# DLRM forward pass: embedding lookup, pairwise dot products, three-layer MLP

A Trainium2 kernel in raw Bass, and a series of changes to it. Each change is traced through the code, then its result is given.

The batch is handled as 16 tiles of 128 rows, in four blocks of four tiles. Pool gathers most embedding rows by indirect DMA into a ten-slot ring `rows_in`, and PE transposes them through `turn_ps`. The first `HOT_TABLES[n]` of the 1000-row tables of block n are instead picked by one-hot matmuls against a high and a low half held in SBUF, split from rows that SP stages in `h1`. PE forms the pairwise products per tile, while Vector and Scalar move results between PSUM and SBUF for the three layers of each group. PE, Vector and Scalar walk the same lists of pieces from `at_first`, `between` and `at_start_of`, and counting semaphores order the engines and the buffer reuse.

## The inputs

The reference program's inputs, by name, type and shape:

~~~text
r_dense_features: float32 [2048, 128]
ids: int32 [2048, 26]
tbl_0: float32 [1000, 128]
tbl_1: float32 [12500, 128]
tbl_2: float32 [1250, 128]
tbl_3: float32 [125000, 128]
tbl_4: float32 [1250, 128]
tbl_5: float32 [1250, 128]
tbl_6: float32 [1250, 128]
tbl_7: float32 [1000, 128]
tbl_8: float32 [1000, 128]
tbl_9: float32 [12500, 128]
tbl_10: float32 [1000, 128]
tbl_11: float32 [1250, 128]
tbl_12: float32 [1250, 128]
tbl_13: float32 [1250, 128]
tbl_14: float32 [1250, 128]
tbl_15: float32 [1000, 128]
tbl_16: float32 [1250, 128]
tbl_17: float32 [12500, 128]
tbl_18: float32 [12500, 128]
tbl_19: float32 [1250, 128]
tbl_20: float32 [1250, 128]
tbl_21: float32 [1250, 128]
tbl_22: float32 [1000, 128]
tbl_23: float32 [1000, 128]
tbl_24: float32 [1250, 128]
tbl_25: float32 [1250, 128]
W_top1: float32 [607, 512]
b_top1: float32 [512]
W_top2: float32 [512, 256]
b_top2: float32 [256]
W_top3: float32 [256, 1]
~~~

## The kernel

This version passes the check below.

~~~python
from contextlib import ExitStack
import concourse.bass as bass
from concourse import mybir
F32 = mybir.dt.float32
F32R = mybir.dt.float32r
I32 = mybir.dt.int32
ALU = mybir.AluOpType
ACT = mybir.ActivationFunctionType
P = 128
D = 128
QUAD = 32
J = P // QUAD
BANK = 512
BLOCK = 4
E_RING = 10
X_SLOTS = 2
HOT_RING = 4
GATHER_GROUP = 4
HOT_TABLES = [5, 7, 7, 7]
ONE_HOT_ROWS = 1000
ALONE = 0
GROUPS = [4, 4, 4, 4]
def runs(positions):
    out = []
    for i, x in enumerate(positions):
        if out and x == out[-1][1] + out[-1][2]:
            out[-1][2] += 1
        else:
            out.append([i, x, 1])
    return out
def dlrm_kernel(nc, dense, ids, id_columns, tables, w1, b1, w2, b2, w3, out):
    B = dense.shape[0]
    TILES = B // P
    F = len(tables)
    V = F + 1
    PAIRS = V * (V - 1) // 2
    N1, N2 = w2.shape
    M1, M2 = N1 // P, N2 // P
    CH = 3
    PC = PAIRS // CH
    assert PC * CH == PAIRS and PC <= P and sum(GROUPS) == TILES and B == P * TILES
    hot = [f for f in range(F) if tables[f].shape[0] == ONE_HOT_ROWS]
    KR = 125
    KC = ONE_HOT_ROWS // KR
    NH = max(HOT_TABLES)
    BLOCKS = TILES // BLOCK
    assert len(hot) >= NH and len(HOT_TABLES) == BLOCKS
    units = [(n, i) for n in range(BLOCKS) for i in range(HOT_TABLES[n])]
    units_to = [sum(HOT_TABLES[:n]) for n in range(BLOCKS + 1)]
    UNITS = len(units)
    first_unit = [units.index(next(x for x in units if x[1] == i)) for i in range(NH)]
    members = []
    for t in range(TILES):
        arrive = [0] + [f + 1 for f in range(F) if f not in hot[:HOT_TABLES[t // BLOCK]]]
        members.append([arrive[g:g + GATHER_GROUP] for g in range(0, len(arrive), GATHER_GROUP)])
    group_at = [sum(len(m) for m in members[:t]) for t in range(TILES)]
    ring_rows = [0] * E_RING
    gathers_by = []
    for k, m in enumerate(m for tile in members for m in tile):
        ring_rows[k % E_RING] += len(m) - (0 in m)
        gathers_by.append(ring_rows[k % E_RING])
    XW = P * V
    PAD = QUAD - V
    first_pair = [g * (V - 1) - g * (g - 1) // 2 for g in range(V)]
    g_first = [sum(GROUPS[:g]) for g in range(len(GROUPS))]
    g_last = [g_first[g] + GROUPS[g] - 1 for g in range(len(GROUPS))]
    group_of = [g for g, w in enumerate(GROUPS) for _ in range(w)]
    STEPS = UNITS * KC
    def steps_before(t):
        n, k = divmod(t, BLOCK)
        here, then = units_to[min(n + 1, BLOCKS)] * KC, units_to[min(n + 2, BLOCKS)] * KC
        return here + (then - here) * k // BLOCK
    BURSTS = 4
    FILLS = [range(r, min(r + J, V - 1)) for r in range(0, V - 1, J)]
    rows_of = lambda g: [("rows", g, r) for r in FILLS]
    pairs_of = lambda g: [("pairs", g, c) for c in range(CH)]
    layer1_of = lambda g: [("layer1", g, m) for m in range(M1)]
    layer2_of = lambda g: [("layer2", g, m) for m in range(M2)]
    layer3_of = lambda g: [("layer3", g, 0)]
    after = {(t, i): [] for t in range(TILES) for i in range(BURSTS)}
    before = {t: [] for t in range(TILES + 1)}
    for g, e in enumerate(g_last):
        left = TILES - 1 - e
        if left >= 4:
            after[e + 1, 0] += rows_of(g)[:4]
            after[e + 1, 1] += rows_of(g)[4:]
            after[e + 1, 2] += pairs_of(g)[:1]
            after[e + 1, 3] += pairs_of(g)[1:]
            if left > 4:
                places = [(e + 2, 0), (e + 2, 2), (e + 3, 0), (e + 3, 2), (e + 4, 0), (e + 4, 2), (e + 5, 3)]
            else:
                places = [(e + 2, 0), (e + 2, 1), (e + 2, 2), (e + 2, 3), (e + 3, 1), (e + 3, 2), (e + 3, 3)]
            for place, part in zip(places, layer1_of(g) + layer2_of(g) + layer3_of(g)):
                after[place].append(part)
        else:
            before[e + 1] += rows_of(g) + pairs_of(g) + layer1_of(g) + layer2_of(g) + layer3_of(g)
    def mixed(picks, others):
        out = []
        for n, piece in enumerate(others):
            out += picks[len(picks) * n // len(others):len(picks) * (n + 1) // len(others)] + [piece]
        return out if others else list(picks)
    def steps_after(t, i):
        s0, s1 = steps_before(t), steps_before(t + 1)
        return min(s1, s0 - (-(s1 - s0) // BURSTS) * (i + 1))
    def between(t, i):
        picks = [("pick", t, s) for s in range(steps_after(t, i - 1), steps_after(t, i))]
        turns = [("turn", t + 1, g) for g in range(2 * i, 2 * i + 2)
                 if t + 1 < TILES - ALONE and g < len(members[t + 1])]
        return mixed(picks, turns + after[t, i])
    def at_first():
        out = []
        for s in range(steps_before(0)):
            out.append(("pick", 0, s))
            out += [("turn", 0, g) for g in range(len(members[0]))
                    if s + 1 == steps_before(0) * (4 * len(members[0]) + 6 * (g + 1)) // (10 * len(members[0]))]
        return out
    def at_start_of(t):
        return before[t] + [("turn", t, g) for g in range(len(members[t]) if TILES - ALONE <= t < TILES else 0)]
    use_at = {}
    for t in range(TILES + 1):
        for piece in before[t] + [x for i in range(BURSTS) for x in after.get((t, i), [])]:
            use_at[piece] = len(use_at)
    ctx = ExitStack()
    with ctx:
        def sb(name, shape, dt=F32):
            return ctx.enter_context(nc.sbuf_tensor(name, shape, dt))
        def sem(name):
            return ctx.enter_context(nc.semaphore(name))
        ident = sb("ident", [P, P])
        ids_sb = sb("ids_sb", [P, TILES * F], I32)
        row_of_i = sb("row_of_i", [P, KC], I32)
        row_of = sb("row_of", [P, KC])
        rows_in = sb("rows_in", [P, E_RING, GATHER_GROUP, D])
        vecs = sb("vecs", [P, X_SLOTS, XW + PAD])
        tab_hi = sb("tab_hi", [P, NH, KC, D], F32R)
        tab_lo = sb("tab_lo", [P, NH, KC, D], F32R)
        id_rows = sb("id_rows", [P, 2, BANK], I32)
        hots = sb("hots", [P, HOT_RING, BANK], F32R)
        picked = sb("picked", [P, 2, NH, BANK])
        gram = sb("gram", [P, V - 1, BLOCK, QUAD])
        pairs_row = sb("pairs_row", [P, J, PAIRS])
        pairs_col = sb("pairs_col", [P, CH, BLOCK, J, QUAD])
        dense_col = sb("dense_col", [P, 2, BLOCK, P])
        w1_dense = sb("w1_dense", [P, 2, N1])
        w1_pairs = sb("w1_pairs", [P, CH, N1])
        w2_sb = sb("w2_sb", [P, M1, N2])
        w3_sb = sb("w3_sb", [P, M2])
        b1_sb = sb("b1_sb", [P, M1])
        b2_sb = sb("b2_sb", [P, M2])
        h1 = sb("h1", [P, M1, BANK])
        h2 = sb("h2", [P, M2, BANK])
        y_sb = sb("y_sb", [P, TILES])
        stage = [h1[:, 2 * s:2 * s + 2, :].rearrange("p a n -> p (a n)")[0:KR, 0:KC * D] for s in range(2)]
        turn_ps = ctx.enter_context(nc.psum_tensor("turn_ps", [P, BANK], F32))
        gram_ps = [ctx.enter_context(nc.psum_tensor(f"gram_ps{i}", [P, BANK], F32)) for i in range(2)]
        mlp_ps = [ctx.enter_context(nc.psum_tensor(f"mlp_ps{i}", [P, BANK], F32)) for i in range(2)]
        pick_ps = [ctx.enter_context(nc.psum_tensor(f"pick_ps{i}", [P, BANK], F32)) for i in range(2)]
        ids_ps = ctx.enter_context(nc.psum_tensor("ids_ps", [P, BANK], F32))
        ids_landed = sem("ids_landed")
        landed = [sem(f"landed{s}") for s in range(E_RING)]
        dense_landed = [sem(f"dense_landed{s}") for s in range(2)]
        table_landed = [sem(f"table_landed{s}") for s in range(2)]
        id_rows_landed = [sem(f"id_rows_landed{s}") for s in range(2)]
        weights_landed = sem("weights_landed")
        ident_ready = sem("ident_ready")
        row_of_made = sem("row_of_made")
        row_of_ready = sem("row_of_ready")
        pads_zero = sem("pads_zero")
        w1_added = sem("w1_added")
        table_hi = sem("table_hi")
        table_lo = sem("table_lo")
        turned = sem("turned")
        turn_taken = sem("turn_taken")
        vecs_ready = sem("vecs_ready")
        ids_shown = sem("ids_shown")
        hot_made = sem("hot_made")
        hot_used = sem("hot_used")
        pick_taken = sem("pick_taken")
        gram_done = sem("gram_done")
        gram_taken = sem("gram_taken")
        bank_full = [sem(f"bank_full{i}") for i in range(2)]
        bank_taken = [sem(f"bank_taken{i}") for i in range(2)]
        y_stored = sem("y_stored")
        WEIGHT_LOADS = 2 + CH + 4
        block = ctx.enter_context(nc.Block())
        def wait_taken(eng, number):
            eng.wait_ge(bank_taken[number % 2], number // 2 + 1)
        def slot_vecs(t):
            return vecs[:, t % X_SLOTS, 0:XW].rearrange("p (s v) -> p s v", v=V)
        def unit_ids(u):
            n, i = units[u]
            return id_columns[hot[i]:hot[i] + 1, n * BANK:(n + 1) * BANK].to_broadcast([P, BANK])
        def units_shown(t):
            return min(UNITS, -(-min(STEPS, steps_before(t + 1) + HOT_RING) // KC))
        @block.sync
        def _(sp):
            sp.dma_start(ids_sb[:, :], ids.rearrange("(p t) f -> p (t f)", t=TILES)).then_inc(ids_landed, 16)
            def load_dense(t):
                k = group_at[t]
                if k >= E_RING:
                    sp.wait_ge(turned, k - E_RING + 1)
                sp.dma_start(rows_in[:, k % E_RING, 0, :],
                             dense.rearrange("(p t) d -> t p d", t=TILES)[t]).then_inc(dense_landed[t % 2], 16)
            def load_ids(u):
                if u >= 2:
                    sp.wait_ge(ids_shown, u - 1)
                sp.dma_start(id_rows[:, u % 2, :], unit_ids(u)).then_inc(id_rows_landed[u % 2], 16)
            def load_table(i):
                if i >= 2:
                    sp.wait_ge(table_lo, i - 1)
                sp.dma_start(stage[i % 2], tables[hot[i]].rearrange("(p c) d -> p (c d)", c=KC)
                             ).then_inc(table_landed[i % 2], 16)
            def load_unit(u):
                for i in range(NH):
                    if first_unit[i] == u + 1:
                        load_table(i)
                load_ids(u)
            load_table(0)
            load_unit(0)
            load_unit(1)
            load_dense(0)
            load_dense(1)
            sp.dma_start(w1_dense[:, 0, :], w1[0:D, :]).then_inc(weights_landed, 16)
            sp.dma_start(w1_dense[:, 1, :], w1[D + PAIRS:2 * D + PAIRS, :]).then_inc(weights_landed, 16)
            for c in range(CH):
                sp.dma_start(w1_pairs[0:PC, c, :], w1[D + c * PC:D + (c + 1) * PC, :]).then_inc(weights_landed, 16)
            sp.dma_start(w2_sb[:, :, :], w2.rearrange("(k p) n -> p k n", p=P)).then_inc(weights_landed, 16)
            sp.dma_start(w3_sb[:, :], w3.rearrange("(k p) n -> p (k n)", p=P),
                         allow_slow_non_contiguous=True).then_inc(weights_landed, 16)
            sp.dma_start(b1_sb[:, :], b1.rearrange("(k p) -> p k", p=P),
                         allow_slow_non_contiguous=True).then_inc(weights_landed, 16)
            sp.dma_start(b2_sb[:, :], b2.rearrange("(k p) -> p k", p=P),
                         allow_slow_non_contiguous=True).then_inc(weights_landed, 16)
            for u in range(2, units_to[1]):
                load_unit(u)
            u = units_to[1]
            for t in range(TILES):
                while u < units_shown(t):
                    load_unit(u)
                    u += 1
                if t + 2 < TILES:
                    load_dense(t + 2)
            wait_taken(sp, use_at["layer3", len(GROUPS) - 1, 0])
            sp.dma_start(out.rearrange("(p t) n -> p (t n)", t=TILES), y_sb[:, :]).then_inc(y_stored, 16)
            sp.wait_ge(y_stored, 16)
        @block.gpsimd
        def _(pool):
            nc.gpsimd.memset(ident[:, :], 0.0).then_inc(row_of_made, 1)
            pool.wait_ge(row_of_made, 1)
            nc.gpsimd.affine_select(out=ident[:, :], in_=ident[:, :], compare_op=ALU.not_equal, fill=1.0, base=0,
                                    pattern=[[-1, P]], channel_multiplier=1).then_inc(ident_ready, 1)
            nc.gpsimd.iota(row_of_i[:, :], [[1, KC]], base=0, channel_multiplier=KC).then_inc(row_of_made, 1)
            pool.wait_ge(ids_landed, 16)
            for t in range(TILES):
                for g, group in enumerate(members[t]):
                    k = group_at[t] + g
                    if k >= E_RING:
                        pool.wait_ge(turned, k - E_RING + 1)
                    for i, pos in enumerate(group):
                        if pos == 0:
                            continue
                        f = pos - 1
                        nc.gpsimd.indirect_dma_start(
                            rows_in[:, k % E_RING, i, :], None, tables[f],
                            bass.IndirectOffsetOnAxis(ap=ids_sb[:, t * F + f:t * F + f + 1], axis=0),
                        ).then_inc(landed[k % E_RING], 16)
        @block.tensor
        def _(pe):
            def take_bank(number):
                if number >= 2:
                    wait_taken(pe, number - 2)
                return number % 2
            def turn(t, g):
                k = group_at[t] + g
                pe.wait_ge(landed[k % E_RING], 16 * gathers_by[k])
                if g == 0:
                    pe.wait_ge(dense_landed[t % 2], 16 * (t // 2 + 1))
                if k >= 1:
                    pe.wait_ge(turn_taken, k)
                for i in range(len(members[t][g])):
                    mm = nc.tensor.transpose(turn_ps[:, i * P:(i + 1) * P],
                                             rows_in[:, k % E_RING, i, :], ident[:, :])
                mm.then_inc(turned, 1)
            def pick(s):
                u, c = divmod(s, KC)
                i = units[u][1]
                if u == first_unit[i] and c == 0:
                    pe.wait_ge(table_lo, i + 1)
                    pe.wait_ge(table_hi, i + 1)
                if c == 0 and u >= 2:
                    pe.wait_ge(pick_taken, u - 1)
                pe.wait_ge(hot_made, s + 1)
                nc.tensor.matmul(pick_ps[u % 2][:, :], tab_hi[0:KR, i, c, :], hots[0:KR, s % HOT_RING, :],
                                 start=(c == 0), stop=False)
                nc.tensor.matmul(pick_ps[u % 2][:, :], tab_lo[0:KR, i, c, :], hots[0:KR, s % HOT_RING, :],
                                 start=False, stop=(c == KC - 1)).then_inc(hot_used, 1)
            def products(t, i):
                flat = vecs[:, t % X_SLOTS, :]
                h, q0 = divmod(i * QUAD // BURSTS, QUAD // 2)
                if i == 0:
                    pe.wait_ge(vecs_ready, t + 1)
                if t >= 1 and q0 == 0:
                    pe.wait_ge(gram_taken, 2 * (t - 1) + h + 1)
                for q in range(q0, q0 + QUAD // BURSTS):
                    for j in range(J):
                        s = QUAD * j + QUAD // 2 * h + q
                        mm = nc.tensor.matmul(gram_ps[h][QUAD * j:QUAD * (j + 1), q * V:(q + 1) * V],
                                              flat[:, s * V:s * V + QUAD], flat[:, s * V:(s + 1) * V],
                                              start=True, stop=True)
                if q == QUAD // 2 - 1:
                    mm.then_inc(gram_done, 1)
            def rows(g, fill):
                w = GROUPS[g] * QUAD
                if fill[0] == 0:
                    pe.wait_ge(gram_taken, 2 * (g_last[g] + 1))
                b = take_bank(use_at["rows", g, fill])
                for i, f in enumerate(fill):
                    mm = nc.tensor.transpose(mlp_ps[b][0:w, i * P:(i + 1) * P],
                                             gram[:, f, 0:GROUPS[g], :].rearrange("p k q -> p (k q)"), ident[:, :])
                mm.then_inc(bank_full[b], 1)
            def pairs(g, c):
                w = GROUPS[g] * QUAD
                if c == 0:
                    wait_taken(pe, use_at["rows", g, FILLS[-1]])
                b = take_bank(use_at["pairs", g, c])
                for j in range(J):
                    mm = nc.tensor.transpose(mlp_ps[b][0:PC, j * w:(j + 1) * w],
                                             pairs_row[0:w, j, c * PC:(c + 1) * PC], ident[0:w, 0:w])
                mm.then_inc(bank_full[b], 1)
            def layer1(g, m):
                n = GROUPS[g] * P
                if g == 0 and m == 0:
                    pe.wait_ge(w1_added, 1)
                    pe.wait_ge(weights_landed, 16 * WEIGHT_LOADS)
                if m == 0:
                    pe.wait_ge(vecs_ready, g_last[g] + 1)
                    wait_taken(pe, use_at["pairs", g, CH - 1])
                b = take_bank(use_at["layer1", g, m])
                nc.tensor.matmul(mlp_ps[b][:, 0:n], w1_dense[:, 0, m * P:(m + 1) * P],
                                 dense_col[:, g % 2, 0:GROUPS[g], :].rearrange("p k s -> p (k s)"),
                                 start=True, stop=False)
                for c in range(CH):
                    mm = nc.tensor.matmul(
                        mlp_ps[b][:, 0:n], w1_pairs[0:PC, c, m * P:(m + 1) * P],
                        pairs_col[0:PC, c, 0:GROUPS[g], :, :].rearrange("p k j q -> p (k j q)"),
                        start=False, stop=(c == CH - 1))
                mm.then_inc(bank_full[b], 1)
            def layer2(g, m):
                n = GROUPS[g] * P
                b = take_bank(use_at["layer2", g, m])
                for k in range(M1):
                    wait_taken(pe, use_at["layer1", g, k])
                    mm = nc.tensor.matmul(mlp_ps[b][:, 0:n], w2_sb[:, k, m * P:(m + 1) * P], h1[:, k, 0:n],
                                          start=(k == 0), stop=(k == M1 - 1))
                mm.then_inc(bank_full[b], 1)
            def layer3(g, _):
                b = take_bank(use_at["layer3", g, 0])
                for m in range(M2):
                    wait_taken(pe, use_at["layer2", g, m])
                for k in range(GROUPS[g]):
                    for m in range(M2):
                        mm = nc.tensor.matmul(mlp_ps[b][:, k:k + 1], h2[:, m, k * P:(k + 1) * P], w3_sb[:, m:m + 1],
                                              start=(m == 0), stop=(m == M2 - 1))
                mm.then_inc(bank_full[b], 1)
            share = {"pick": lambda t, s: pick(s), "turn": turn, "rows": rows, "pairs": pairs, "layer1": layer1,
                     "layer2": layer2, "layer3": layer3}
            pe.wait_ge(ident_ready, 1)
            pe.wait_ge(pads_zero, X_SLOTS)
            for name, x, y in at_first():
                share[name](x, y)
            for t in range(TILES):
                for name, x, y in at_start_of(t):
                    share[name](x, y)
                for i in range(BURSTS):
                    products(t, i)
                    for name, x, y in between(t, i):
                        share[name](x, y)
            for name, x, y in at_start_of(TILES):
                share[name](x, y)
        @block.vector
        def _(dve):
            def bank_ready(number):
                dve.wait_ge(bank_full[number % 2], number // 2 + 1)
                return number % 2
            def low_half(i):
                dve.wait_ge(table_landed[i % 2], 16 * (i // 2 + 1))
                dve.wait_ge(table_hi, i + 1)
                nc.vector.tensor_tensor(tab_lo[0:KR, i, :, :].rearrange("p c d -> p (c d)"), stage[i % 2],
                                        tab_hi[0:KR, i, :, :].rearrange("p c d -> p (c d)"),
                                        ALU.subtract).then_inc(table_lo, 1)
            def hot(s):
                u, c = divmod(s, KC)
                if c == 0:
                    for i in range(NH):
                        if first_unit[i] == u + 1:
                            low_half(i)
                    dve.wait_ge(ids_shown, u + 1)
                if s >= HOT_RING:
                    dve.wait_ge(hot_used, s - HOT_RING + 1)
                nc.vector.tensor_scalar(hots[0:KR, s % HOT_RING, :], ids_ps[0:KR, :], row_of[0:KR, c:c + 1], None,
                                        ALU.is_equal).then_inc(hot_made, 1)
            def take_products(t, h):
                g = group_of[t]
                k = t - g_first[g]
                dve.wait_ge(gram_done, 2 * t + h + 1)
                nc.vector.tensor_copy(
                    gram[:, :, k, QUAD // 2 * h:QUAD // 2 * (h + 1)].rearrange("p g q -> p q g"),
                    gram_ps[h][:, 0:QUAD // 2 * V].rearrange("p (q g) -> p q g", g=V)[:, :, 0:V - 1],
                ).then_inc(gram_taken, 1)
            def rows(g, fill):
                w = GROUPS[g] * QUAD
                b = bank_ready(use_at["rows", g, fill])
                for i, f in enumerate(fill):
                    src = mlp_ps[b][0:w, i * P:(i + 1) * P].rearrange("p (j v) -> p j v", j=J)
                    op = nc.vector.tensor_copy(
                        pairs_row[0:w, :, first_pair[f]:first_pair[f] + V - 1 - f], src[:, :, f + 1:V])
                op.then_inc(bank_taken[b], 1)
            def pairs(g, c):
                w = GROUPS[g]
                b = bank_ready(use_at["pairs", g, c])
                nc.vector.tensor_copy(
                    pairs_col[0:PC, c, 0:w, :, :].rearrange("p k j q -> p j k q"),
                    mlp_ps[b][0:PC, 0:J * w * QUAD].rearrange("p (j k q) -> p j k q", j=J, q=QUAD),
                ).then_inc(bank_taken[b], 1)
            def pick(t, s):
                if s + HOT_RING < STEPS:
                    hot(s + HOT_RING)
            share = {"pick": pick, "rows": rows, "pairs": pairs}
            def do_share(pieces):
                for name, x, y in pieces:
                    if name in share:
                        share[name](x, y)
            for s in range(X_SLOTS):
                nc.vector.memset(vecs[:, s, XW:XW + PAD], 0.0).then_inc(pads_zero, 1)
            dve.wait_ge(row_of_made, 2)
            nc.vector.tensor_copy(row_of[:, :], row_of_i[:, :]).then_inc(row_of_ready, 1)
            dve.wait_ge(row_of_ready, 1)
            low_half(0)
            for s in range(HOT_RING):
                hot(s)
            do_share(at_first())
            dve.wait_ge(weights_landed, 16 * WEIGHT_LOADS)
            nc.vector.tensor_tensor(w1_dense[:, 0, :], w1_dense[:, 0, :], w1_dense[:, 1, :],
                                    ALU.add).then_inc(w1_added, 1)
            for t in range(TILES):
                do_share(at_start_of(t))
                for i in range(BURSTS):
                    do_share(between(t, i))
                    if (i + 1) % (BURSTS // 2) == 0:
                        take_products(t, i // (BURSTS // 2))
            do_share(at_start_of(TILES))
        @block.scalar
        def _(act):
            def high_half(i):
                act.wait_ge(table_landed[i % 2], 16 * (i // 2 + 1))
                nc.scalar.copy(tab_hi[0:KR, i, :, :].rearrange("p c d -> p (c d)"), stage[i % 2]).then_inc(table_hi, 1)
            def show_ids(u):
                for i in range(NH):
                    if first_unit[i] == u + 1:
                        high_half(i)
                act.wait_ge(id_rows_landed[u % 2], 16 * (u // 2 + 1))
                if u >= 1:
                    act.wait_ge(hot_made, KC * u)
                nc.scalar.copy(ids_ps[:, :], id_rows[:, u % 2, :]).then_inc(ids_shown, 1)
            def take_pick(u):
                n, i = units[u]
                act.wait_ge(hot_used, KC * (u + 1))
                if n >= 2:
                    act.wait_ge(vecs_ready, BLOCK * (n - 1))
                nc.scalar.copy(picked[:, n % 2, i, :], pick_ps[u % 2][:, :]).then_inc(pick_taken, 1)
            def pick(t, s):
                ahead = s + HOT_RING
                if ahead % KC == 0 and ahead < STEPS:
                    show_ids(ahead // KC)
                if s % KC == KC - 1:
                    take_pick(s // KC)
            def take_turned(t, g):
                g_of, slot = group_of[t], slot_vecs(t)
                if t >= X_SLOTS and g == 0:
                    act.wait_ge(gram_done, 2 * (t - X_SLOTS + 1))
                act.wait_ge(turned, group_at[t] + g + 1)
                if g == 0:
                    nc.scalar.copy(dense_col[:, g_of % 2, t - g_first[g_of], :], turn_ps[:, 0:P])
                for i, pos, n in runs(members[t][g]):
                    op = nc.scalar.copy(slot[:, :, pos:pos + n].rearrange("p s v -> p v s"),
                                        turn_ps[:, i * P:(i + n) * P].rearrange("p (v s) -> p v s", v=n))
                op.then_inc(turn_taken, 1)
            def place_picked(t, which):
                n, k = divmod(t, BLOCK)
                if not which:
                    return
                act.wait_ge(pick_taken, units_to[n] + which[-1] + 1)
                for i, pos, m in runs([hot[i] + 1 for i in which]):
                    i += which[0]
                    op = nc.scalar.copy(slot_vecs(t)[:, :, pos:pos + m].rearrange("p s v -> p v s"),
                                        picked[:, n % 2, i:i + m, k * P:(k + 1) * P])
                if which[-1] == HOT_TABLES[n] - 1:
                    op.then_inc(vecs_ready, 1)
            def bank_ready(number):
                act.wait_ge(bank_full[number % 2], number // 2 + 1)
                return number % 2
            def layer1(g, m):
                n = GROUPS[g] * P
                if g == 0 and m == 0:
                    act.wait_ge(table_lo, NH)
                    act.wait_ge(weights_landed, 16 * WEIGHT_LOADS)
                b = bank_ready(use_at["layer1", g, m])
                nc.scalar.activation(h1[:, m, 0:n], mlp_ps[b][:, 0:n], ACT.Relu,
                                     bias=b1_sb[:, m:m + 1]).then_inc(bank_taken[b], 1)
            def layer2(g, m):
                n = GROUPS[g] * P
                b = bank_ready(use_at["layer2", g, m])
                nc.scalar.activation(h2[:, m, 0:n], mlp_ps[b][:, 0:n], ACT.Relu,
                                     bias=b2_sb[:, m:m + 1]).then_inc(bank_taken[b], 1)
            def layer3(g, _):
                b = bank_ready(use_at["layer3", g, 0])
                nc.scalar.copy(y_sb[:, g_first[g]:g_first[g] + GROUPS[g]],
                               mlp_ps[b][:, 0:GROUPS[g]]).then_inc(bank_taken[b], 1)
            share = {"pick": pick, "turn": take_turned, "layer1": layer1, "layer2": layer2, "layer3": layer3}
            def do_share(pieces):
                for name, x, y in pieces:
                    if name in share:
                        share[name](x, y)
            high_half(0)
            show_ids(0)
            do_share(at_first())
            place_picked(0, range(HOT_TABLES[0]))
            for t in range(TILES):
                do_share(at_start_of(t))
                if TILES - ALONE <= t:
                    place_picked(t, range(HOT_TABLES[-1]))
                placed = 0
                for i in range(BURSTS):
                    do_share(between(t, i))
                    if i >= BURSTS - 2 and t + 1 < TILES - ALONE:
                        n, k = divmod(t + 1, BLOCK)
                        done = HOT_TABLES[n] if k else steps_after(t, i) // KC - units_to[n]
                        place_picked(t + 1, range(placed, done))
                        placed = done
            do_share(at_start_of(TILES))
def kernel(**inputs):
    import numpy as np
    import concourse.bacc as bacc
    from concourse.bass_utils import run_bass_kernel_spmd
    nc = bacc.Bacc("TRN2", target_bir_lowering=False, num_devices=1)
    arrays = {}
    def dram_in(name, a):
        a = np.ascontiguousarray(a)
        arrays[name] = a
        return nc.dram_tensor(name, a.shape, mybir.dt.from_np(a.dtype), kind="ExternalInput").ap()
    ids = np.asarray(inputs["ids"])
    B, F = ids.shape
    tiles = B // P
    dense = dram_in("dense", inputs["r_dense_features"])
    ids_ap = dram_in("ids", ids)
    id_columns = dram_in("id_columns", ids.reshape(P, tiles, F).transpose(2, 1, 0).reshape(F, B))
    tables = [dram_in(f"tbl_{f}", inputs[f"tbl_{f}"]) for f in range(F)]
    weights = [dram_in(n, inputs[n]) for n in ("W_top1", "b_top1", "W_top2", "b_top2", "W_top3")]
    out = nc.dram_tensor("y", (B, 1), F32, kind="ExternalOutput").ap()
    dlrm_kernel(nc, dense, ids_ap, id_columns, tables, *weights, out)
    r = run_bass_kernel_spmd(nc, [arrays], core_ids=[0])
    return r.results[0]["y"]
~~~

## The check

Each version is built for the chip and then run in the instruction-level simulator with its race detector on. The run must end, and the outputs must be finite and agree with the reference within bounds. A version can fail by a data race (a PSUM bank conflict among them), a semaphore race, a deadlock, NaN or inf, wrong values, a read of memory that it has not written, or a refusal by the build. The simulator fills memory that was never written with NaN and refuses most reads of bytes that still belong to an earlier tile.

## Change 1, to the kernel above

~~~diff
--- before.py
+++ after.py
@@ -16,7 +16,7 @@
 X_SLOTS = 2
 HOT_RING = 4
 GATHER_GROUP = 4
-HOT_TABLES = [5, 7, 7, 7]
+HOT_TABLES = [4, 6, 7, 7]
 ONE_HOT_ROWS = 1000
 ALONE = 0
 GROUPS = [4, 4, 4, 4]
~~~

The change sets HOT_TABLES to [4, 6, 7, 7], so the first two blocks each pick one table fewer by one-hot matmul and gather one more. Two things are to be checked: whether place_picked copies every picked table of a block before vecs_ready rises for its first tile, and whether low_half of the last table can raise table_lo to NH without needing Scalar to pass layer1 of group 0.

`units_to` becomes [0, 4, 10, 17, 24]. In tile 3 the picks run from step 68 to 80, so `done` is 77 // 8 - 4 = 5 after burst 2 and 80 // 8 - 4 = 6 after burst 3. Scalar copies tables 0 to 4 and then table 5, and only the second call meets `which[-1] == HOT_TABLES[n] - 1`. Tiles 8 and 12 get six tables and then the seventh. The first place holds.

Table 6 first occurs in block 2, so `first_unit[6]` is 16. Its `high_half` lies in `show_ids(15)` and its `low_half` in `hot(120)`, both at pick 116. `steps_before(6)` is 108, so that pick belongs to tile 6. But `layer1(0, 0)` is in `after[5, 0]`, where Scalar stops at `act.wait_ge(table_lo, NH)` with 6 against 7.

Vector runs on to `hot(104)`, where `dve.wait_ge(ids_shown, u + 1)` asks for 14. The fourteenth increment is Scalar's `show_ids(13)` at pick 100, in `between(5, 1)`, behind `layer1`. Scalar waits for Vector's `low_half(6)`, and Vector waits for Scalar, so neither moves again.

Verdict: it deadlocks.

Result: the version deadlocked.

~~~text
DeadlockException: Deadlock detected!
simulate(): machine quiescent with 40 timeline(s) still parked — deadlock:
  core 0 I-117: parked on SemWait { wait: SyncWait { sync_type: semaphore, id: 128, ant_name: Some("ids_shown"), wait_mode: sem_ge_imm, wait_value: Some(14), wait_reg: None }, receive_overhead_ns: 0 }
  core 0 I-2541: parked on DeviceAcquire { device: Engine { engine: PE, component: WAIT_STAGE }, role: OTHER, parts: DeviceParts { mask: 65535, mode: 0 } }
  core 0 I-2541: parked on SemWait { wait: SyncWait { sync_type: semaphore, id: 126, ant_name: Some("turn_taken"), wait_mode: sem_ge_imm, wait_value: Some(39), wait_reg: None }, receive_overhead_ns: 29 }
  core 0 I-2542: parked on DeviceAcquire { device: Engine { engine: PE, component: WAIT_STAGE }, role: OTHER, parts: DeviceParts { mask: 65535, mode: 0 } }
[cut]
~~~

## Change 2, to the kernel above

~~~diff
--- before.py
+++ after.py
@@ -97,7 +97,7 @@
     def mixed(picks, others):
         out = []
         for n, piece in enumerate(others):
-            out += picks[len(picks) * n // len(others):len(picks) * (n + 1) // len(others)] + [piece]
+            out += [piece] + picks[len(picks) * n // len(others):len(picks) * (n + 1) // len(others)]
         return out if others else list(picks)
     def steps_after(t, i):
         s0, s1 = steps_before(t), steps_before(t + 1)
@@ -106,7 +106,7 @@
         picks = [("pick", t, s) for s in range(steps_after(t, i - 1), steps_after(t, i))]
         turns = [("turn", t + 1, g) for g in range(2 * i, 2 * i + 2)
                  if t + 1 < TILES - ALONE and g < len(members[t + 1])]
-        return mixed(picks, turns + after[t, i])
+        return mixed(picks, mixed(after[t, i], turns))
     def at_first():
         out = []
         for s in range(steps_before(0)):
~~~

The change makes mixed put each piece ahead of its share of picks, and makes between interleave the after pieces with the turns. Two things are to be checked: whether the waits of each moved turn depend only on work that precedes it in every engine's order, and whether the pieces using mlp_ps still run in use_at order on every engine.

`turn(t + 1, g)` is placed in tile t. On PE it waits for `turn_taken` of the previous turn, for its gathers and, at g = 0, for dense rows. Pool's gathers and SP's `load_dense` wait for `turned` of ten groups earlier. SP's `load_dense(t + 1)` is issued up front for t = 0 and otherwise in its loop t - 1, behind `load_ids(u)` with 8u < `steps_before(t)` + 4; `show_ids(u - 2)`, which that awaits, is at pick 8u - 20, before tile t. On Scalar, `take_turned` at g = 0 asks `gram_done` for 2t, the products through tile t - 1. PE, Vector and Scalar walk one list, so each wait names the same or an earlier piece. The first place holds.

`mixed` cuts its first argument into contiguous shares and keeps the second in order, so `mixed(after[t, i], turns)` leaves `after[t, i]` in list order, whole when there are no turns. `use_at` numbers the pieces in that same order, with bursts ascending. Use number n therefore finds `bank_taken[n % 2]` at n // 2 in `take_bank`, and its consumer finds `bank_full` at n // 2 + 1, on whichever engine drains it.

Verdict: it passes the check.

Result: the version passed the check.

## Change 3, to the kernel above

~~~diff
--- before.py
+++ after.py
@@ -16,7 +16,7 @@
 X_SLOTS = 2
 HOT_RING = 4
 GATHER_GROUP = 4
-HOT_TABLES = [5, 7, 7, 7]
+HOT_TABLES = [3, 7, 7, 7]
 ONE_HOT_ROWS = 1000
 ALONE = 0
 GROUPS = [4, 4, 4, 4]
@@ -283,8 +283,8 @@
                 mm.then_inc(turned, 1)
             def pick(s):
                 u, c = divmod(s, KC)
-                i = units[u][1]
-                if u == first_unit[i] and c == 0:
+                i = u % NH
+                if u < NH and c == 0:
                     pe.wait_ge(table_lo, i + 1)
                     pe.wait_ge(table_hi, i + 1)
                 if c == 0 and u >= 2:
@@ -391,9 +391,8 @@
             def hot(s):
                 u, c = divmod(s, KC)
                 if c == 0:
-                    for i in range(NH):
-                        if first_unit[i] == u + 1:
-                            low_half(i)
+                    if u + 1 < NH:
+                        low_half(u + 1)
                     dve.wait_ge(ids_shown, u + 1)
                 if s >= HOT_RING:
                     dve.wait_ge(hot_used, s - HOT_RING + 1)
@@ -455,15 +454,14 @@
                 act.wait_ge(table_landed[i % 2], 16 * (i // 2 + 1))
                 nc.scalar.copy(tab_hi[0:KR, i, :, :].rearrange("p c d -> p (c d)"), stage[i % 2]).then_inc(table_hi, 1)
             def show_ids(u):
-                for i in range(NH):
-                    if first_unit[i] == u + 1:
-                        high_half(i)
+                if u + 1 < NH:
+                    high_half(u + 1)
                 act.wait_ge(id_rows_landed[u % 2], 16 * (u // 2 + 1))
                 if u >= 1:
                     act.wait_ge(hot_made, KC * u)
                 nc.scalar.copy(ids_ps[:, :], id_rows[:, u % 2, :]).then_inc(ids_shown, 1)
             def take_pick(u):
-                n, i = units[u]
+                n, i = divmod(u, NH)
                 act.wait_ge(hot_used, KC * (u + 1))
                 if n >= 2:
                     act.wait_ge(vecs_ready, BLOCK * (n - 1))
~~~

The change sets HOT_TABLES to [3, 7, 7, 7] and replaces lookups in units and first_unit by arithmetic on u and NH in pick, hot, show_ids and take_pick. Two things are to be checked: whether u % NH and divmod(u, NH) give the table and block that units[u] gives, and whether high_half(u + 1) awaits a table that load_unit can load by then.

`units_to` is [0, 3, 10, 17, 24], so `units[3]` is (1, 0). The new lines give 3 % 7 = 3 and `divmod(3, 7)` = (0, 3): table 3 in place of table 0, stored in block 0's half of `picked`. The mapping is wrong from unit 3 on. Its first step is 24, which belongs to tile 0, after the 24 steps of `at_first`.

The engines stop sooner. SP still loads by `first_unit` = [0, 1, 2, 6, 7, 8, 9], so `load_table(3)` is in `load_unit(5)`. Scalar reaches `show_ids(2)` at pick 12, and its first act is now `high_half(3)`, which waits for `table_landed[1]` to reach 32. Only `load_table(1)` has raised it, to 16.

SP meanwhile is in `load_unit(4)`, where `sp.wait_ge(ids_shown, u - 1)` asks for 3. `show_ids(0)` and `show_ids(1)` gave 2, and the third increment is on the copy that ends `show_ids(2)`, behind `high_half(3)`. SP's `load_table(3)` is behind that wait. Scalar waits for SP and SP for Scalar, so the wrong mapping is never exercised.

Verdict: it deadlocks.

Result: the version deadlocked.

~~~text
DeadlockException: Deadlock detected!
simulate(): machine quiescent with 14 timeline(s) still parked — deadlock:
  Core 0: ACT waits for SP, SP waits for ACT.
  Core 0: ACT is stuck at I-5503 (TensorCopy, kernel.py:455): table_landed1 (Sem114) is 16 and must be >= 32. SP I-77 (DMACopy, kernel.py:211) would add 16, but comes 1 instruction after I-75, where SP is stuck; 1 more instruction would add to it.
  Core 0: SP is stuck at I-75 (DMACopy, kernel.py:207): ids_shown (Sem128) is 2 and must be >= 3. ACT I-5506 (TensorCopy, kernel.py:462) would add 1, but comes 2 instructions after I-5503, where ACT is stuck; 21 more instructions would add to it.
[cut]
~~~

## Change 4, to the kernel above

~~~diff
--- before.py
+++ after.py
@@ -16,7 +16,7 @@
 X_SLOTS = 2
 HOT_RING = 4
 GATHER_GROUP = 4
-HOT_TABLES = [5, 7, 7, 7]
+HOT_TABLES = [3, 7, 7, 7]
 ONE_HOT_ROWS = 1000
 ALONE = 0
 GROUPS = [4, 4, 4, 4]
~~~

The change sets HOT_TABLES to [3, 7, 7, 7], so the first block picks three tables by one-hot matmul and gathers the others. Two things are to be checked: whether low_half of the last table raises table_lo to NH before Scalar's order reaches layer1 of group 0, which overwrites h1, and whether at_first, with fewer steps, still emits every turn of tile 0 exactly once.

`units_to` is [0, 3, 10, 17, 24] and `first_unit[6]` is 9, so `high_half(6)` is in `show_ids(8)` and `low_half(6)` in `hot(64)`, both at pick 60. `steps_before(2)` is 52 and `steps_before(3)` is 66, which puts that pick in tile 2. `units_shown(2)` is 9, so SP issues `load_table(6)` in its loop 2, after a `table_lo` wait for 5; that count is `low_half(4)`, in `hot(48)` at pick 44. `layer1(0, 0)` is in `after[5, 0]`, three tiles later in Scalar's order. Its `act.wait_ge(table_lo, NH)` therefore awaits work that needs nothing behind it, and `h1` is overwritten only once the last reader of `stage` is done.

`at_first` now has 24 steps. With G groups in tile 0, turn g is emitted where s + 1 equals 24 * (4G + 6(g + 1)) // (10G). That is at least 9 for g = 0, exactly 24 for g = G - 1, and never falls as g grows. Each value is met by exactly one s of 0 to 23, so every turn appears once and in order.

Verdict: it passes the check.

Result: the version passed the check.

## Change 5, to the kernel above

~~~diff
--- before.py
+++ after.py
@@ -16,7 +16,7 @@
 X_SLOTS = 2
 HOT_RING = 4
 GATHER_GROUP = 4
-HOT_TABLES = [5, 7, 7, 7]
+HOT_TABLES = [7, 7, 7, 7]
 ONE_HOT_ROWS = 1000
 ALONE = 0
 GROUPS = [4, 4, 4, 4]
@@ -44,7 +44,7 @@
     KC = ONE_HOT_ROWS // KR
     NH = max(HOT_TABLES)
     BLOCKS = TILES // BLOCK
-    assert len(hot) >= NH and len(HOT_TABLES) == BLOCKS
+    assert len(hot) >= NH == HOT_TABLES[0] and len(HOT_TABLES) == BLOCKS
     units = [(n, i) for n in range(BLOCKS) for i in range(HOT_TABLES[n])]
     units_to = [sum(HOT_TABLES[:n]) for n in range(BLOCKS + 1)]
     UNITS = len(units)
~~~

The change sets HOT_TABLES to seven for every block and extends the assert to require that HOT_TABLES[0] equals NH. Two things are to be checked: whether load_dense and the gathers reuse a rows_in slot only after turned covers its last reader, now with fewer groups per tile, and whether load_table's waits on table_lo let all seven tables pass through stage during at_first.

Group k uses slot `k % E_RING`, so the slot's previous group is k - 10. Both `load_dense` and the gathers first wait for `turned` to reach `k - E_RING + 1`, the count that group k - 10 brings. `mm.then_inc(turned, 1)` sits on that group's last transpose, and the Trainium skill's page "TensorE: Matmul & The Clock Gate" states that matmuls complete in program order, so all its reads are done. `PC <= P` caps V at 28, hence at most 21 members and 6 groups per tile. `load_dense(t + 2)` then awaits a turn of tile t or earlier, emitted before tile t starts, so SP is not held up. The first place holds.

`first_unit` is 0 to 6, so `load_table(u + 1)` is in `load_unit(u)` and, from table 2 on, waits for `table_lo` to reach u. That count is `low_half(u - 1)`, in `hot(8 * (u - 2))` or before the first `hot`. The consumers of table u + 1 are in `show_ids(u)` and `hot(8 * u)`, at least 8 steps later. `low_half(6)` comes at pick 36 of the 56 in `at_first`, so all seven tables pass through.

Verdict: it passes the check.

Result: the version passed the check.

## Change 6, on top of change 4

~~~diff
--- before.py
+++ after.py
@@ -16,10 +16,10 @@
 X_SLOTS = 2
 HOT_RING = 4
 GATHER_GROUP = 4
-HOT_TABLES = [3, 7, 7, 7]
+HOT_TABLES = [4, 7, 7, 5]
 ONE_HOT_ROWS = 1000
 ALONE = 0
-GROUPS = [4, 4, 4, 4]
+GROUPS = [4, 4, 4, 2, 2]
 def runs(positions):
     out = []
     for i, x in enumerate(positions):
~~~

The change sets HOT_TABLES to [4, 7, 7, 5] and splits the last group of four tiles into two groups of two. Two things are to be checked: whether h1 keeps group 2's layer1 results until its layer2 reads them, given where group 3's pieces are placed, and whether dense_col[:, g % 2] keeps group 2's columns until its last layer1 while tile 14 is turned.

`g_last` becomes [3, 7, 11, 13, 15]. Group 2 has `left` = 4: its four `layer1` pieces take `after[13, 0]` to `after[13, 3]`, and its `layer2` pieces take `after[14, 1]` and `after[14, 2]`. Group 3 has `left` = 2, so all its pieces go into `before[14]`, which PE, Vector and Scalar run first in tile 14. There Scalar writes `h1[:, m, 0:n]` with n = 256. When PE reaches `layer2` of group 2 it reads `h1[:, k, 0:n]` with n = 512. Its `wait_taken` on group 2's `layer1` was met in tile 13 and protects nothing. Columns 0:256 now hold tiles 12 and 13, so tiles 8 and 9 receive outputs computed from other rows.

Groups 2 and 4 share `dense_col` index 0. `turns + after[t, i]` puts `turn(14, 0)` ahead of `layer1(2, 0)` in `between(13, 0)`, and `take_turned` copies tile 14 over tile 8's columns before they are read. This second fault happens earlier, but it spoils only columns 0:128 of `h1`, which group 3 replaces before `layer2`. The lost `h1` decides the output.

Verdict: it gives wrong values.

Result: the version gave wrong values.

~~~text
output 0 (2048, 1): relative error 4.688e-01 (under 2e-2 is asked for); farthest at (233, 0): -0.5428476333618164 for 0.7468392848968506
~~~
